# A change to a kernel

A Trainium2 kernel in raw Bass. Each change is traced through the code before it is run; then its result is given, and at the end why.

## The inputs

From the reference program:

~~~python
kernel_name = 'mk_xattn_ffn_d2_seqx_r8_9f516b'
~~~

The reference program's inputs, by name, type and shape:

~~~text
x: float32 [128, 64, 128]
ctx_1024: float32 [128, 64, 128]
L0_ffn_w1: float32 [512, 128]
L0_ffn_conv_w: float32 [512, 1, 3]
L0_ffn_conv_b: float32 [512]
L0_ffn_w2: float32 [128, 512]
L1_ffn_w1: float32 [512, 128]
L1_ffn_w2: float32 [128, 512]
~~~

## The kernel

This version passes the check below. Parts that the changes do not touch are left out, as marked.

~~~python
import concourse.bass as bass
from concourse import mybir
from contextlib import ExitStack
import numpy as np
F32 = mybir.dt.float32
F16 = mybir.dt.float16
ALU = mybir.AluOpType
ACT = mybir.ActivationFunctionType
AX = mybir.AxisListType
P = 128
NB, SEQ, D = 128, 64, 128
HID = 512
HEADS, HD = 16, 8
TILES = NB * SEQ // P
G = 4
NG = TILES // G
SPG = G * P // SEQ
CH = HID // P
SLOT = 32
VW = 2 * (2 * HD + 1)
AVN = 96
EPS = 1e-5
MAGIC = 1.5 * 2 ** 23
HALF_MAGIC = 1.5 * 2 ** 10
C_CREDIT = 1
HBANK = (1, 2, 6, 7)
BACK_LAG = {"B": 3, "D": 3}
LEAD = 2
CBUF = 4
def wait(eng, sem, count):
    if not (isinstance(count, int) and count <= 0):
        eng.wait_ge(sem, count)
def run_stages(eng, bodies, between, extra):
    names = list(bodies)
    if names[0] != "A":
        for i in sorted(extra):
            extra[i]()
    def one(s, i):
        bodies[s](i, i % CBUF)
        if s == "A" and i in extra:
            extra[i]()
    for k, s in enumerate(names):
        if k == 0:
            one(s, -2)
            one(s, -1)
        for i in range(LEAD):
            one(s, i)
        with eng.Fori(0, (NG - 2 * LEAD) // CBUF) as j:
            for u in range(LEAD, LEAD + CBUF):
                bodies[s](CBUF * j + u, u % CBUF)
        for i in range(NG - LEAD, NG):
            one(s, i)
        for i in range(LEAD):
            if k + 1 < len(names):
                bodies[names[k + 1]](i - LEAD, (i - LEAD) % CBUF)
            one(s, NG + i)
        if k + 1 < len(names):
            between(names[k + 1])
def there(i):
    return not isinstance(i, int) or 0 <= i < NG
def program(nc, x, ctx_, w1a, conv_w, conv_b, w2a, w1b, w2b, tab, pads, out, stages="ABCD"):
    es = ExitStack()
    def sb(name, shape, dt=F32):
        return es.enter_context(nc.sbuf_tensor(name, shape, dt))
    def sem(name):
        return es.enter_context(nc.semaphore(name))
# ... lines 67 to 69 left out
    with es:
        X = sb("X", [P, TILES, D])
# ... lines 72 to 75 left out
        ident16 = pad16[:, 2 * HEADS * SLOT:]
# ... lines 77 to 103 left out
        ctxb = sb("ctxb", [P, CBUF, G, D])
# ... lines 105 to 123 left out
        rb = sb("rb", [P, G, D])
        qr = sb("qr", [P, G, D])
        kr = sb("kr", [P, G, D])
        qp = sb("qp", [P, 2, G, HEADS, SLOT], F16)
        kp = sb("kp", [P, 2, G, HEADS, SLOT], F16)
        vx = sb("vx", [P, 2, G, HEADS // 2 * VW + AVN - VW])
        qT4 = sb("qT4", [P, 2, 4, P], F16)
        kbd = sb("kbd", [P, G, 4, 2, 4, SEQ], F16)
        q2T = sb("q2T", [P, 2, 4, P], F16)
        pT = sb("pT", [P, 2, 2 * HID])
        nm = sb("nm", [P, 2, HEADS])
        rden = sb("rden", [P, HEADS // 2, 2])
        O = sb("O", [P, 2, G, D])
        ps = es.enter_context(nc.psum_tensor("ps", [P, 8, 512], F32))
        def bank16(b):
            return ps[:, b, :].bitcast(F16)
        x_in = [sem(f"x_in{k}") for k in range(3)]
# ... lines 141 to 145 left out
        ln_chain = {s: sem(f"ln_chain_{s}") for s in stages}
        var_ready = {s: sem(f"var_ready_{s}") for s in stages}
        rstd_ready = {s: sem(f"rstd_ready_{s}") for s in stages}
        n_ready = {s: sem(f"n_ready_{s}") for s in stages}
        x_done = {s: sem(f"x_done_{s}") for s in stages}
        before = {s: stages[k - 1] if k else None for k, s in enumerate(stages)}
        def stage_start(eng, s):
            eng.wait_ge(x_done[before[s]], NG + (C_CREDIT if before[s] == "C" else 0))
# ... lines 154 to 161 left out
        c_ctx = [sem(f"c_ctx{c}") for c in range(CBUF)]
        c_rope, c_qr, c_kr = sem("c_rope"), sem("c_qr"), sem("c_kr")
        c_hiq, c_hik, c_lo = sem("c_hiq"), sem("c_hik"), sem("c_lo")
        c_qtr, c_ktr, c_qT, c_kT, c_kTa = sem("c_qtr"), sem("c_ktr"), sem("c_qT"), sem("c_kT"), sem("c_kTa")
        c_s1, c_max, c_m = sem("c_s1"), sem("c_max"), sem("c_m")
        c_q2tr, c_q2T, c_s2, c_exp, c_av = sem("c_q2tr"), sem("c_q2T"), sem("c_s2"), sem("c_exp"), sem("c_av")
        c_rden, c_o, c_mh, c_vx = sem("c_rden"), sem("c_o"), sem("c_mh"), sem("c_vx")
        block = es.enter_context(nc.Block())
        def xs(i):
            return X[:, bass.ds(i * G, G), :]
        def xt_(i, t):
            return X[:, bass.ds(i * G + t, 1), :].rearrange("p a d -> p (a d)")
        def nth(i, c):
            return (i - c) // CBUF + 1
        def later(i, t, d):
            return i + (t + d) // G, (t + d) % G
        @block.sync
        def _(sp):
            def x_load(k, lo, hi):
                sp.dma_start(X[:, lo * G:hi * G, :], xg[:, lo * G:hi * G, :]).then_inc(x_in[k], 16)
            def ctx_load(i, arrived):
                sp.dma_start(ctxb[:, i, :, :], cg[:, i * G:(i + 1) * G, :]).then_inc(arrived[i], 16)
            def ctx_ring(arrived, used):
                with sp.Fori(0, NG // CBUF - 1) as j:
                    for c in range(CBUF):
                        sp.wait_ge(used, CBUF * j + (c + 1))
                        sp.dma_start(ctxb[:, c, :, :], cg[:, bass.ds(j * (CBUF * G) + (CBUF + c) * G, G), :]).then_inc(arrived[c], 16)
# ... lines 189 to 219 left out
        def _(v):
            V = nc.vector
# ... lines 222 to 225 left out
            def weight_sums():
                v.wait_ge(sets, 1)
                v.wait_ge(w_in, 6 * 16)
                V.tensor_reduce(wsum[:, :], wall[:, :, :], AX.X, ALU.add, apply_absolute_value=True).then_inc(w_abs, 1)
# ... lines 230 to 251 left out
            def weight_conv():
                for hl in range(2):
                    for k in range(3):
                        for c in range(CH):
                            t = V.tensor_scalar(wk[:, hl, k, c, :], tern[:, 0, c * D:(c + 1) * D],
                                                cwhl[:, hl, c, k:k + 1], None, ALU.mult)
                t.then_inc(w_ready, 1)
            def ln_stats(s, i):
                wait(v, n_ready[s], i)
                if isinstance(i, int) and i < LEAD and before[s]:
                    v.wait_ge(x_done[before[s]], i + 1 + (C_CREDIT if before[s] == "C" else 0))
                if isinstance(i, int) and not before[s]:
                    for k in {0: [0], 2: [1], 3: [2]}.get(i, []):
                        v.wait_ge(x_in[k], 16)
                for t in range(G):
                    o = V.bn_stats(stats[:, t, :], xt_(i, t))
                o.then_inc(ln_chain[s], 1)
                v.wait_ge(ln_chain[s], 2 * i + 1)
                V.tensor_copy(spare[:, :], stats[:, 0, 0:1])
                for t in range(G):
                    o = V.bn_aggr(mv[:, t, :], stats[:, t, :])
                o.then_inc(ln_chain[s], 1)
                v.wait_ge(ln_chain[s], 2 * i + 2)
                V.tensor_scalar(nmean[:, :], mv[:, :, 0], -1.0, None, ALU.mult)
                V.tensor_scalar(veps[:, :], mv[:, :, 1], EPS, None, ALU.add).then_inc(var_ready[s], 1)
            def a_evac(i):
                v.wait_ge(a_ntr, i + 1)
                wait(v, a_x1, i)
                V.tensor_copy(nT[:, :, :], ps[:, 0, :].rearrange("p (t q) -> p t q", t=G)).then_inc(a_nT, 1)
            def a_body(i, c):
                if there(i + 2):
# ... lines 283 to 295 left out
            def ffn(s):
# ... lines 297 to 300 left out
                def in_abs(i, p):
                    v.wait_ge(n_ready[s], i + 1)
                    V.tensor_reduce(nabs[:, :], n[:, p, :, :], AX.X, ALU.max, apply_absolute_value=True).then_inc(w["q_chain"], 1)
                def scale_in(i, p):
                    v.wait_ge(w["q_chain"], qc * i + 1)
                    V.tensor_scalar(nabs[:, :], nabs[:, :], 1e-5, 1.0 / 127.0, ALU.max, ALU.mult).then_inc(w["q_chain"], 1)
                    v.wait_ge(w["q_chain"], qc * i + 2)
                    V.reciprocal(qs[:, :], nabs[:, :]).then_inc(w["q_chain"], 1)
                    if s == "D":
                        V.tensor_scalar(rsc[:, p, :], nabs[:, :], wscale[:, m1:m1 + 1], None, ALU.mult).then_inc(w["in_scale"], 1)
# ... lines 311 to 324 left out
                def hid_max(i, t):
                    T = 4 * i + t
                    v.wait_ge(w["hid_act"], T + 1)
                    V.tensor_reduce(habs[:, t:t + 1], h[:, t, :], AX.X, ALU.max, apply_absolute_value=True).then_inc(w["h_chain"], 1)
                def hid_scale(i, t):
                    T = 4 * i + t
                    v.wait_ge(w["h_chain"], 2 * T + 1)
                    V.tensor_scalar(hinv[:, t:t + 1], habs[:, t:t + 1], 1e-5, 1.0 / 127.0, ALU.max, ALU.mult).then_inc(w["h_chain"], 1)
                    v.wait_ge(w["h_chain"], 2 * T + 2)
                    V.reciprocal(hs[:, t:t + 1], hinv[:, t:t + 1]).then_inc(w["h_scale"], 1)
                def add_out(i, p):
                    v.wait_ge(w["o_done"], i + 1)
                    for t in range(G):
                        xt = xt_(i, t)
                        o = V.scalar_tensor_tensor(xt, ps[:, 4 + p, t * D:(t + 1) * D], hr[:, G * p + t:G * p + t + 1], xt, ALU.mult, ALU.add)
                    o.then_inc(x_done[s], 1)
                def body(i, c):
                    p = c % 2
                    if there(i - 2):
                        add_out(i - 2, p)
                    if there(i + 1):
                        in_abs(i + 1, 1 - p)
                        scale_in(i + 1, 1 - p)
                        quant_in(i + 1, 1 - p)
                    if there(i):
                        hid_max(i, 0)
                        hid_scale(i, 0)
                    if there(i):
                        hid_max(i, 1)
                        hid_scale(i, 1)
                    if there(i + 2):
                        ln_stats(s, i + 2)
                    if there(i):
                        hid_max(i, 2)
                        hid_scale(i, 2)
                    if there(i):
                        hid_max(i, 3)
                        hid_scale(i, 3)
                return body
            def c_stage():
                def evac_k(T, u):
                    v.wait_ge(c_ktr, T + 1)
                    wait(v, c_s2, T - 3)
                    for g_ in range(3):
                        rows = slice(SLOT * g_, SLOT * (g_ + 1))
                        o = V.tensor_copy(kbd[rows, u, :, :, g_, :].rearrange("p r b j -> p (r b) j"),
                                          bank16(4)[rows, 0:HID].rearrange("p (u j) -> p u j", j=SEQ))
                    o.then_inc(c_kT, 1)
                def maxima(T, p, t):
                    v.wait_ge(c_s1, T + 1)
                    V.tensor_reduce(nm[:, t % 2, :], ps[:, 0:2, :].rearrange("p a (u j) -> p (a u) j", j=SEQ),
                                    AX.X, ALU.max, negate=True).then_inc(c_max, 1)
                    v.wait_ge(c_max, T + 1)
                    V.tensor_copy(qp[:, p, t, :, 28], nm[:, t % 2, :]).then_inc(c_mh, 1)
                    v.wait_ge(c_mh, T + 1)
                    V.tensor_tensor(qp[:, p, t, :, 29], nm[:, t % 2, :], qp[:, p, t, :, 28], ALU.subtract).then_inc(c_m, 1)
                def normalise(T, p, t, i):
                    v.wait_ge(c_av, T + 1)
                    av = ps[:, 6, 0:HEADS // 2 * VW].rearrange("p (h b w) -> p h b w", h=HEADS // 2, b=2)
                    V.reciprocal(rden[:, :, :], av[:, :, :, 2 * HD]).then_inc(c_rden, 1)
                    if t == 0:
                        wait(v, x_done["C"], C_CREDIT + (i - 1))
                    v.wait_ge(c_rden, T + 1)
                    for b in range(2):
                        for hp in range(2):
                            src = slice(SEQ * hp, SEQ * (hp + 1))
                            o = V.tensor_tensor(
                                O[SEQ * b:SEQ * (b + 1), p, t, :].rearrange("p (h w d) -> p h w d", w=2, d=HD)[:, :, hp, :],
                                av[src, :, b, HD * hp:HD * (hp + 1)],
                                rden[src, :, b:b + 1].broadcast_to([SEQ, HEADS // 2, HD]), ALU.mult)
                    o.then_inc(c_o, 1)
                def body(i, c):
                    p = c % 2
                    for t in range(G):
                        T = G * i + t
                        if there(i - 1):
                            normalise(T - 4, 1 - p, t, i - 1)
                        g1_, t1 = later(i, t, 1)
                        if there(g1_):
                            evac_k(T + 1, t1)
                        if t == 0 and there(i + 2):
                            ln_stats("C", i + 2)
                        if there(i):
                            maxima(T, p, t)
                return body
            bodies = {s: a_body if s == "A" else c_stage() if s == "C" else ffn(s) for s in stages}
            run_stages(v, bodies, lambda s: stage_start(v, s), {-2: weight_sums, -1: weight_scales, 0: weight_ternary, 1: weight_conv,
                                                                17: lambda: v.wait_ge(zeros, 6)})
        @block.gpsimd
        def _(g):
            POOL = nc.gpsimd
            def power(s, i):
                g.wait_ge(var_ready[s], i + 1)
                POOL.tensor_tensor(rstd[:, :], veps[:, :], mhalf[:, :], ALU.pow).then_inc(rstd_ready[s], 1)
                g.wait_ge(rstd_ready[s], 2 * i + 1)
                POOL.tensor_tensor(nbias[:, :], nmean[:, :], rstd[:, :], ALU.mult).then_inc(rstd_ready[s], 1)
            def a_body(i, c):
                if there(i + 2):
                    power("A", i + 2)
            def ffn(s):
                w = f[s]
                lag = BACK_LAG[s]
                m2 = 1 if s == "B" else 3
                def low(i):
                    g.wait_ge(w["v_hi"], i + 1)
                    POOL.tensor_tensor(vhl[:, 1, :, :], vq[:, :, :], vhl[:, 0, :, :], ALU.subtract).then_inc(w["front"], 1)
                def quant_in(i, p):
                    g.wait_ge(w["in_scale"], i + 1)
                    wait(g, w["front_tr"], i)
                    POOL.tensor_tensor(spare2[:, :], qs[:, 0:1], qs[:, 0:1], ALU.mult)
                    for t in range(G):
                        o = POOL.tensor_scalar(vhl[:, 0, t, :], n[:, p, t, :], qs[:, t:t + 1], HALF_MAGIC, ALU.mult, ALU.add)
                    o.then_inc(w["front"], 1)
                def quant(i, t, p):
                    T = 4 * i + t
                    g.wait_ge(w["h_scale"], T + 1)
                    wait(g, w["h_tr"], T - 3)
                    POOL.tensor_tensor(hr[:, G * p + t:G * p + t + 1], hinv[:, t:t + 1], wscale[:, m2:m2 + 1], ALU.mult)
                    POOL.tensor_scalar(hq[:, t, :], h[:, t, :], hs[:, t:t + 1], HALF_MAGIC, ALU.mult, ALU.add).then_inc(w["h_q"], 1)
                def body(i, c):
                    p = c % 2
                    if there(i + 1):
                        if s == "B":
                            low(i + 1)
                        else:
                            quant_in(i + 1, 1 - p)
                    if there(i):
                        quant(i, 0, p)
                    if there(i):
                        quant(i, 1, p)
                    if there(i + 2):
                        power(s, i + 2)
                    if there(i):
                        quant(i, 2, p)
                        quant(i, 3, p)
                return body
            def c_stage():
                def rope(i, src, cos, sin):
                    def table(a):
                        return a.unsqueeze(1).broadcast_to([P, G, D])
                    POOL.tensor_tensor(ra[:, :, :], src, table(cos), ALU.mult)
                    for w in range(2):
                        for t in range(G):
                            s_ = src[:, t, :].rearrange("p (h w d) -> p h w d", w=2, d=HD // 2)[:, :, 1 - w, :]
                            t_ = sin.rearrange("p (h w d) -> p h w d", w=2, d=HD // 2)[:, :, w, :]
                            d_ = rb[:, t, :].rearrange("p (h w d) -> p h w d", w=2, d=HD // 2)[:, :, w, :]
                            o = POOL.tensor_tensor(d_, s_, t_, ALU.mult)
                    o.then_inc(c_rope, 1)
                def rope_q(i, p):
                    g.wait_ge(n_ready["C"], i + 1)
                    rope(i, n[:, p, :, :], cosq, sinq)
                    g.wait_ge(c_rope, 2 * i + 2)
                    wait(g, c_lo, 2 * i)
                    POOL.tensor_tensor(qr[:, :, :], ra[:, :, :], rb[:, :, :], ALU.add).then_inc(c_qr, 1)
                    g.wait_ge(c_qr, i + 1)
                def rope_k(i, c):
                    g.wait_ge(c_ctx[c], 16 * nth(i, c))
                    rope(i, ctxb[:, c, :, :], cosk, sink)
                    g.wait_ge(c_rope, 2 * i + 1)
                    wait(g, c_lo, 2 * i - 1)
                    POOL.tensor_tensor(kr[:, :, :], ra[:, :, :], rb[:, :, :], ALU.add).then_inc(c_kr, 1)
                    g.wait_ge(c_kr, i + 1)
                g.sem_inc(x_done["C"], C_CREDIT)
                def add(i, p):
                    g.wait_ge(c_o, 4 * i + 4)
                    POOL.tensor_tensor(xs(i), xs(i), O[:, p, :, :], ALU.add).then_inc(x_done["C"], 1)
                def low_k(i, p):
                    g.wait_ge(c_hik, i + 1)
                    POOL.tensor_tensor(kp[:, p, :, :, 16:24].rearrange("p t h d -> p (t h) d"), kr[:, :, :].rearrange("p t (h d) -> p (t h) d", d=HD),
                                       kp[:, p, :, :, 0:8].rearrange("p t h d -> p (t h) d"), ALU.subtract).then_inc(c_lo, 1)
                def low_q(i, p):
                    g.wait_ge(c_hiq, i + 1)
                    POOL.tensor_tensor(qp[:, p, :, :, 8:16].rearrange("p t h d -> p (t h) d"), qr[:, :, :].rearrange("p t (h d) -> p (t h) d", d=HD),
                                       qp[:, p, :, :, 0:8].rearrange("p t h d -> p (t h) d"), ALU.subtract).then_inc(c_lo, 1)
                def body(i, c):
                    p = c % 2
                    if there(i + 1):
                        low_k(i + 1, 1 - p)
                    if there(i + 2):
                        power("C", i + 2)
                        rope_k(i + 2, (c + 2) % CBUF)
                    if there(i + 1):
                        low_q(i + 1, 1 - p)
                    if there(i + 2):
                        rope_q(i + 2, p)
                    if there(i - 1):
                        add(i - 1, 1 - p)
                return body
            POOL.memset(spare2[:, :], 0.0)
            POOL.memset(mhalf[:, :], -0.5).then_inc(zeros, 1)
            g.wait_ge(zeros, 1)
            def zero_taps():
                POOL.memset(vT[:, :, :, :, :, :], 0.0).then_inc(zeros, 1)
            def zero_keys():
                POOL.memset(kbd[:, :, :, :, :, :], 0.0).then_inc(zeros, 1)
            def value_constants():
                POOL.memset(vx[:, :, :, :], 0.0).then_inc(zeros, 1)
                g.wait_ge(zeros, 4)
                for b in range(2):
                    POOL.memset(vx[SEQ * b:SEQ * (b + 1), :, :, 0:HEADS // 2 * VW].rearrange(
                        "p a t (h w) -> p (a t) h w", w=VW)[:, :, :, b * (2 * HD + 1) + 2 * HD], 1.0).then_inc(zeros, 1)
                g.wait_ge(zeros, 6)
# ... lines 527 to 529 left out
        def _(a):
            S = nc.scalar
# ... lines 532 to 537 left out
            def ln_apply(s, i, p):
                a.wait_ge(rstd_ready[s], 2 * i + 2)
                for t in range(G):
                    o = S.activation(n[:, p, t, :], xt_(i, t), ACT.Identity, bias=nbias[:, t:t + 1], scale=rstd[:, t:t + 1])
                o.then_inc(n_ready[s], 1)
# ... lines 543 to 554 left out
            def ffn(s):
                w = f[s]
                lag = BACK_LAG[s]
                taps = 3 if s == "B" else 1
                def front(i, p, tap):
                    a.wait_ge(w["front_tr"], i + 1)
                    if s == "B":
                        src = bank16(0).rearrange("p (b q) -> p b q", q=SEQ)
                        dst = vT[:, p, tap, :, :, :].rearrange("p a b q -> p (a b) q")
                        o = S.copy(dst[:, :, max(1 - tap, 0):SEQ + min(1 - tap, 0)],
                                   src[:, :, max(tap - 1, 0):SEQ + min(tap - 1, 0)])
                    else:
                        o = S.activation(qT[:, p, :, :], bank16(0)[:, 0:HID].rearrange("p (t q) -> p t q", t=G), ACT.Copy, bias=-HALF_MAGIC)
                    o.then_inc(w["front_T"], 1)
                def act(i, t, p):
                    T = 4 * i + t
                    a.wait_ge(w["hid"], T + 1)
                    wait(a, w["h_q"], T - 3)
                    if s == "B":
                        S.activation(h[:, t, :], ps[:, HBANK[t], :], ACT.Silu, scale=wscale[:, 0:1]).then_inc(w["hid_act"], 1)
                    else:
                        S.activation(h[:, t, :], ps[:, HBANK[t], :], ACT.Gelu, scale=rsc[:, p, t:t + 1]).then_inc(w["hid_act"], 1)
                def back(T, k):
                    a.wait_ge(w["h_tr"], T + 1)
                    S.activation(hqT[:, k, :, :], bank16(3)[:, k * HID:(k + 1) * HID].rearrange("p (c q) -> p c q", c=CH), ACT.Copy, bias=-HALF_MAGIC).then_inc(w["h_T"], 1)
                def body(i, c):
                    p = c % 2
                    for t in range(G):
                        T = G * i + t
                        if t == 3 and there(i + 1):
                            for tap in range(min(taps, 2)):
                                front(i + 1, 1 - p, tap)
                        if there(i):
                            act(i, t, p)
                        if t == 3 and there(i + 1) and s == "B":
                            front(i + 1, 1 - p, 2)
                        if there(later(i, t, -lag)[0]):
                            back(T - lag, (t - lag) % 2)
                        if t == 3 and there(i + 2):
                            ln_apply(s, i + 2, p)
                return body
            def c_stage():
                def high_q(i, p):
                    a.wait_ge(c_qr, i + 1)
                    wait(a, c_q2tr, 4 * (i - 1))
                    q3 = qr[:, :, :].rearrange("p t (h d) -> p (t h) d", d=HD)
                    qd = qp[:, p, :, :, :].rearrange("p t h s -> p (t h) s")
                    S.copy(qd[:, :, 0:8], q3)
                    S.copy(qd[:, :, 16:24], q3).then_inc(c_hiq, 1)
                def high_k(i, p):
                    a.wait_ge(c_kr, i + 1)
                    wait(a, c_ktr, 4 * (i - 1))
                    k3 = kr[:, :, :].rearrange("p t (h d) -> p (t h) d", d=HD)
                    kd = kp[:, p, :, :, :].rearrange("p t h s -> p (t h) s")
                    S.copy(kd[:, :, 0:8], k3)
                    S.copy(kd[:, :, 8:16], k3).then_inc(c_hik, 1)
                def values(i, p, c, b):
                    if b == 0:
                        a.wait_ge(c_kr, i + 1)
                        wait(a, c_av, 4 * (i - 1))
                    if True:
                        for t in range(G):
                            rows = slice(SEQ * b, SEQ * (b + 1))
                            w = 2 * HD + 1
                            o = S.copy(vx[rows, p, t, 0:HEADS // 2 * VW].rearrange("p (h w) -> p h w", w=VW)[:, :, b * w:b * w + 2 * HD],
                                       ctxb[rows, c, t, :].rearrange("p (h w) -> p h w", w=2 * HD))
                    if b == 1:
                        o.then_inc(c_vx, 1)
                def evac_k(T, u):
                    a.wait_ge(c_ktr, T + 1)
                    wait(a, c_s2, T - 3)
                    S.copy(kbd[3 * SLOT:, u, :, :, 3, :].rearrange("p r b j -> p (r b) j"),
                           bank16(4)[3 * SLOT:, 0:HID].rearrange("p (u j) -> p u j", j=SEQ)).then_inc(c_kTa, 1)
                def evac_q(T, k):
                    a.wait_ge(c_qtr, T + 1)
                    wait(a, c_s1, T - 1)
                    S.copy(qT4[:, k, :, :].rearrange("p r q -> p (r q)"), bank16(7)[:, 0:HID]).then_inc(c_qT, 1)
                def evac_q2(T, k):
                    a.wait_ge(c_q2tr, T + 1)
                    wait(a, c_s2, T - 1)
                    S.copy(q2T[:, k, :, :].rearrange("p r q -> p (r q)"), bank16(5)[:, 0:HID]).then_inc(c_q2T, 1)
                def exps(T, k):
                    a.wait_ge(c_s2, T + 1)
                    wait(a, c_av, T - 1)
                    S.activation(pT[:, k, :].rearrange("p (g q) -> p g q", g=2), ps[:, 2:4, :], ACT.Exp).then_inc(c_exp, 1)
                def body(i, c):
                    p = c % 2
                    for t in range(G):
                        T = G * i + t
                        g1_, t1 = later(i, t, 1)
                        if there(g1_):
                            evac_k(T + 1, t1)
                            evac_q(T + 1, t1 % 2)
                        if there(later(i, t, -1)[0]):
                            evac_q2(T - 1, (t - 1) % 2)
                        if there(later(i, t, -2)[0]):
                            exps(T - 2, t % 2)
                        if there(i + 1):
                            if t == 0:
                                high_k(i + 1, 1 - p)
                            if t == 1:
                                high_q(i + 1, 1 - p)
                            if t >= 2:
                                values(i + 1, 1 - p, (c + 1) % CBUF, t - 2)
                        if t == 1 and there(i + 2):
                            ln_apply("C", i + 2, p)
                return body
            def weight_evac():
                a.wait_ge(w_tr, 1)
                for b in range(3):
                    S.copy(convT[:, :, :, :].rearrange("p a k n -> p (a k n)")[:, b * 1024:(b + 1) * 1024], bank16(4 + b))
                S.copy(wT[:, 0:2, :].rearrange("p a n -> p (a n)"), bank16(7))
                S.copy(wT[:, 2, :], bank16(2)[:, 0:HID]).then_inc(w_ev, 1)
                a.wait_ge(zeros, 6)
                a.wait_ge(slots_in, 2 * 2 * G * 16)
# ... lines 670 to 672 left out
        def _(t_):
            T_ = nc.tensor
            t_.wait_ge(tab_in, 16)
            def weight_total():
                t_.wait_ge(sets, 1)
                t_.wait_ge(w_abs, 1)
                T_.matmul(ps[:, 7, 0:4], ones[:, :], wsum[:, :], start=True, stop=True).then_inc(w_tot, 1)
# ... lines 680 to 691 left out
            def last_weight_transposes():
                for c in range(CH):
                    o = T_.transpose(bank16(2)[:, c * P:(c + 1) * P], tern[:, 3, c * P:(c + 1) * P], ident16)
                o.then_inc(w_tr, 1)
            def weights_there():
                t_.wait_ge(w_ev, 1)
                t_.wait_ge(bias_in, 16)
# ... lines 699 to 723 left out
            def ffn(s):
# ... lines 725 to 728 left out
                def front(i, p):
                    t_.wait_ge(w["front"], i + 1)
                    wait(t_, w["front_T"], taps * i)
                    for hl in range(2 if s == "B" else 1):
                        for t in range(G):
                            o = T_.transpose(bank16(0)[:, (hl * G + t) * P:(hl * G + t + 1) * P], vhl[:, hl, t, :], ident16)
                    o.then_inc(w["front_tr"], 1)
                def hidden(i, t, p):
                    T = 4 * i + t
# ... lines 738 to 753 left out
                def tr_back(T, t):
                    k = t % 2
                    t_.wait_ge(w["h_q"], T + 1)
                    wait(t_, w["h_T"], T - 1)
                    for c in range(CH):
                        o = T_.transpose(bank16(3)[:, (k * CH + c) * P:(k * CH + c + 1) * P], hq[:, t, c * P:(c + 1) * P], ident16)
                    o.then_inc(w["h_tr"], 1)
# ... lines 761 to 770 left out
                def body(i, c):
                    p = c % 2
                    for t in range(G):
                        T = G * i + t
                        if there(i):
                            hidden(i, t, p)
                        g3, t3 = later(i, t, -lag - 1)
                        if there(g3):
                            mm2(T - lag - 1, t3, g3, p if t > lag else 1 - p)
                        g2, t2 = later(i, t, -lag)
                        if there(g2):
                            tr_back(T - lag, t2)
                        if t == 2 and there(i + 1):
                            front(i + 1, 1 - p)
                return body
            def c_stage():
                def tr(src, bank, p, t, done):
                    for r in range(4):
                        o = T_.transpose(bank16(bank)[:, r * P:(r + 1) * P], src[:, p, t, 4 * r:4 * r + 4, :].rearrange("p h s -> p (h s)"), ident16)
                    o.then_inc(done, 1)
                def tr_kq(T, p, t, i):
                    if t == 0:
                        t_.wait_ge(c_lo, 2 * i + 2)
                    wait(t_, c_kT, T)
                    wait(t_, c_kTa, T)
                    tr(kp, 4, p, t, c_ktr)
                    wait(t_, c_qT, T)
                    tr(qp, 7, p, t, c_qtr)
                def s1(T, k, t):
                    t_.wait_ge(c_kT, T + 1)
                    t_.wait_ge(c_kTa, T + 1)
                    t_.wait_ge(c_qT, T + 1)
                    wait(t_, c_max, T)
                    for r in range(4):
                        for b in range(2):
                            c = slice(SEQ * b, SEQ * (b + 1))
                            o = T_.matmul(ps[c, r // 2, (r % 2) * 4 * SEQ:(r % 2 + 1) * 4 * SEQ], qT4[:, k, r, c],
                                          kbd[:, t, r, b, :, :].rearrange("p h j -> p (h j)"), start=True, stop=True)
                    o.then_inc(c_s1, 1)
                def tr_q2(T, p, t):
                    t_.wait_ge(c_m, T + 1)
                    wait(t_, c_q2T, T)
                    tr(qp, 5, p, t, c_q2tr)
                def s2(T, k, t):
                    t_.wait_ge(c_q2T, T + 1)
                    wait(t_, c_exp, T)
                    for r in range(4):
                        for b in range(2):
                            c = slice(SEQ * b, SEQ * (b + 1))
                            for h_ in range(4):
                                at = ((r % 2) * 4 + h_) * SEQ
                                o = T_.matmul(ps[c, 2 + r // 2, at:at + SEQ], kbd[:, t, r, b, h_, :], q2T[:, k, r, c],
                                              start=True, stop=True)
                    o.then_inc(c_s2, 1)
                def av(T, k, p, t):
                    t_.wait_ge(c_exp, T + 1)
                    wait(t_, c_o, T)
                    for q in range(HEADS // 2):
                        o = T_.matmul(ps[:, 6, q * VW:q * VW + AVN], pT[:, k, q * P:(q + 1) * P], vx[:, p, t, q * VW:q * VW + AVN],
                                      start=True, stop=True)
                    o.then_inc(c_av, 1)
                def body(i, c):
                    p = c % 2
                    for t in range(G):
                        T = G * i + t
                        if there(i):
                            s1(T, t % 2, t)
                        g1_, t1 = later(i, t, 1)
                        if there(g1_):
                            tr_kq(T + 1, p if t1 else 1 - p, t1, g1_)
                        gm, tm = later(i, t, -1)
                        if there(gm):
                            tr_q2(T - 1, p if t else 1 - p, tm)
                        gm, tm = later(i, t, -2)
                        if there(gm):
                            s2(T - 2, t % 2, tm)
                        gm, tm = later(i, t, -3)
                        if there(gm):
                            if tm == 0:
                                t_.wait_ge(c_vx, gm + 1)
                            av(T - 3, tm % 2, p if t == 3 else 1 - p, tm)
                return body
# ... lines 853 to 855 left out
def constants():
# ... lines 857 to 861 left out
    cos = np.tile(np.cos(emb), (2, HEADS)).astype(f4)
    sin = np.tile(np.sin(emb) * sign, (2, HEADS)).astype(f4)
# ... lines 864 to 868 left out
    hi = b.astype(f2)
    lo = (b - hi.astype(f4)).astype(f2)
# ... lines 871 to 878 left out
_INS = ["x", "ctx_1024", "L0_ffn_w1", "L0_ffn_conv_w", "L0_ffn_conv_b", "L0_ffn_w2", "L1_ffn_w1", "L1_ffn_w2"]
def kernel(**inputs):
# ... lines 881 to 885 left out
    for name, a in [(m, np.ascontiguousarray(inputs[m])) for m in _INS] + [("rope_tables", tab), ("operand_pads", pads)]:
        arrays[f"in_{name}"] = a
        args.append(nc.dram_tensor(f"in_{name}", a.shape, mybir.dt.from_np(a.dtype), kind="ExternalInput").ap())
    args.append(nc.dram_tensor("out_0", (NB, SEQ, D), F32, kind="ExternalOutput").ap())
# ... lines 890 to 892 left out
~~~

## The check

Each version is built for the chip and then run in the instruction-level simulator with its race detector on. The run must end, and the outputs must be finite and agree with the reference within bounds. A version can fail by a data race, a semaphore race, a deadlock, NaN or inf, wrong values, a read of memory that it has not written, or a refusal by the build. The simulator fills memory that was never written with NaN and refuses most reads of bytes that still belong to an earlier tile.

## Change 1, to the kernel above

~~~diff
--- before.py
+++ after.py
@@ -127,9 +127,8 @@
         qp = sb("qp", [P, 2, G, HEADS, SLOT], F16)
         kp = sb("kp", [P, 2, G, HEADS, SLOT], F16)
         vx = sb("vx", [P, 2, G, HEADS // 2 * VW + AVN - VW])
-        qT4 = sb("qT4", [P, 2, 4, P], F16)
+        qqT = sb("qqT", [P, 2, 2, 4, P], F16)
         kbd = sb("kbd", [P, G, 4, 2, 4, SEQ], F16)
-        q2T = sb("q2T", [P, 2, 4, P], F16)
         pT = sb("pT", [P, 2, 2 * HID])
         nm = sb("nm", [P, 2, HEADS])
         rden = sb("rden", [P, HEADS // 2, 2])
@@ -162,9 +161,9 @@
         c_ctx = [sem(f"c_ctx{c}") for c in range(CBUF)]
         c_rope, c_qr, c_kr = sem("c_rope"), sem("c_qr"), sem("c_kr")
         c_hiq, c_hik, c_lo = sem("c_hiq"), sem("c_hik"), sem("c_lo")
-        c_qtr, c_ktr, c_qT, c_kT, c_kTa = sem("c_qtr"), sem("c_ktr"), sem("c_qT"), sem("c_kT"), sem("c_kTa")
+        c_qtr, c_ktr, c_qqT, c_kT, c_kTa = sem("c_qtr"), sem("c_ktr"), sem("c_qqT"), sem("c_kT"), sem("c_kTa")
         c_s1, c_max, c_m = sem("c_s1"), sem("c_max"), sem("c_m")
-        c_q2tr, c_q2T, c_s2, c_exp, c_av = sem("c_q2tr"), sem("c_q2T"), sem("c_s2"), sem("c_exp"), sem("c_av")
+        c_s2, c_exp, c_av = sem("c_s2"), sem("c_exp"), sem("c_av")
         c_rden, c_o, c_mh, c_vx = sem("c_rden"), sem("c_o"), sem("c_mh"), sem("c_vx")
         block = es.enter_context(nc.Block())
         def xs(i):
@@ -256,16 +255,19 @@
                             t = V.tensor_scalar(wk[:, hl, k, c, :], tern[:, 0, c * D:(c + 1) * D],
                                                 cwhl[:, hl, c, k:k + 1], None, ALU.mult)
                 t.then_inc(w_ready, 1)
-            def ln_stats(s, i):
-                wait(v, n_ready[s], i)
-                if isinstance(i, int) and i < LEAD and before[s]:
-                    v.wait_ge(x_done[before[s]], i + 1 + (C_CREDIT if before[s] == "C" else 0))
-                if isinstance(i, int) and not before[s]:
-                    for k in {0: [0], 2: [1], 3: [2]}.get(i, []):
-                        v.wait_ge(x_in[k], 16)
-                for t in range(G):
+            def ln_sums(s, i, tiles):
+                if 0 in tiles:
+                    wait(v, n_ready[s], i)
+                    if isinstance(i, int) and i < LEAD and before[s]:
+                        v.wait_ge(x_done[before[s]], i + 1 + (C_CREDIT if before[s] == "C" else 0))
+                    if isinstance(i, int) and not before[s]:
+                        for k in {0: [0], 2: [1], 3: [2]}.get(i, []):
+                            v.wait_ge(x_in[k], 16)
+                for t in tiles:
                     o = V.bn_stats(stats[:, t, :], xt_(i, t))
-                o.then_inc(ln_chain[s], 1)
+                if G - 1 in tiles:
+                    o.then_inc(ln_chain[s], 1)
+            def ln_moments(s, i):
                 v.wait_ge(ln_chain[s], 2 * i + 1)
                 V.tensor_copy(spare[:, :], stats[:, 0, 0:1])
                 for t in range(G):
@@ -274,6 +276,9 @@
                 v.wait_ge(ln_chain[s], 2 * i + 2)
                 V.tensor_scalar(nmean[:, :], mv[:, :, 0], -1.0, None, ALU.mult)
                 V.tensor_scalar(veps[:, :], mv[:, :, 1], EPS, None, ALU.add).then_inc(var_ready[s], 1)
+            def ln_stats(s, i):
+                ln_sums(s, i, range(G))
+                ln_moments(s, i)
             def a_evac(i):
                 v.wait_ge(a_ntr, i + 1)
                 wait(v, a_x1, i)
@@ -370,18 +375,20 @@
                         o = V.tensor_copy(kbd[rows, u, :, :, g_, :].rearrange("p r b j -> p (r b) j"),
                                           bank16(4)[rows, 0:HID].rearrange("p (u j) -> p u j", j=SEQ))
                     o.then_inc(c_kT, 1)
-                def maxima(T, p, t):
+                def maxima(T, t):
                     v.wait_ge(c_s1, T + 1)
                     V.tensor_reduce(nm[:, t % 2, :], ps[:, 0:2, :].rearrange("p a (u j) -> p (a u) j", j=SEQ),
                                     AX.X, ALU.max, negate=True).then_inc(c_max, 1)
+                def maxima_high(T, p, t):
                     v.wait_ge(c_max, T + 1)
                     V.tensor_copy(qp[:, p, t, :, 28], nm[:, t % 2, :]).then_inc(c_mh, 1)
+                def maxima_low(T, p, t):
                     v.wait_ge(c_mh, T + 1)
                     V.tensor_tensor(qp[:, p, t, :, 29], nm[:, t % 2, :], qp[:, p, t, :, 28], ALU.subtract).then_inc(c_m, 1)
+                def inverse_sums(T, t):
+                    v.wait_ge(c_av, T + 1)
+                    V.reciprocal(rden[:, :, :], values_out(t)[:, :, :, 2 * HD]).then_inc(c_rden, 1)
                 def normalise(T, p, t, i):
-                    v.wait_ge(c_av, T + 1)
-                    av = ps[:, 6, 0:HEADS // 2 * VW].rearrange("p (h b w) -> p h b w", h=HEADS // 2, b=2)
-                    V.reciprocal(rden[:, :, :], av[:, :, :, 2 * HD]).then_inc(c_rden, 1)
                     if t == 0:
                         wait(v, x_done["C"], C_CREDIT + (i - 1))
                     v.wait_ge(c_rden, T + 1)
@@ -390,22 +397,33 @@
                             src = slice(SEQ * hp, SEQ * (hp + 1))
                             o = V.tensor_tensor(
                                 O[SEQ * b:SEQ * (b + 1), p, t, :].rearrange("p (h w d) -> p h w d", w=2, d=HD)[:, :, hp, :],
-                                av[src, :, b, HD * hp:HD * (hp + 1)],
+                                values_out(t)[src, :, b, HD * hp:HD * (hp + 1)],
                                 rden[src, :, b:b + 1].broadcast_to([SEQ, HEADS // 2, HD]), ALU.mult)
                     o.then_inc(c_o, 1)
+                def values_out(t):
+                    return ps[:, 6 + t % 2, 0:HEADS // 2 * VW].rearrange("p (h b w) -> p h b w", h=HEADS // 2, b=2)
                 def body(i, c):
                     p = c % 2
                     for t in range(G):
                         T = G * i + t
-                        if there(i - 1):
-                            normalise(T - 4, 1 - p, t, i - 1)
                         g1_, t1 = later(i, t, 1)
                         if there(g1_):
                             evac_k(T + 1, t1)
-                        if t == 0 and there(i + 2):
-                            ln_stats("C", i + 2)
                         if there(i):
-                            maxima(T, p, t)
+                            maxima(T, t)
+                        if there(i - 1):
+                            inverse_sums(T - 4, t)
+                        if there(i):
+                            maxima_high(T, p, t)
+                        if there(i - 1):
+                            normalise(T - 4, 1 - p, t, i - 1)
+                        if there(i):
+                            maxima_low(T, p, t)
+                        if there(i + 2):
+                            if t < 2:
+                                ln_sums("C", i + 2, (2 * t, 2 * t + 1))
+                            if t == 2:
+                                ln_moments("C", i + 2)
                 return body
             bodies = {s: a_body if s == "A" else c_stage() if s == "C" else ffn(s) for s in stages}
             run_stages(v, bodies, lambda s: stage_start(v, s), {-2: weight_sums, -1: weight_scales, 0: weight_ternary, 1: weight_conv,
@@ -463,12 +481,10 @@
                     def table(a):
                         return a.unsqueeze(1).broadcast_to([P, G, D])
                     POOL.tensor_tensor(ra[:, :, :], src, table(cos), ALU.mult)
+                    def part(a, w):
+                        return a.rearrange("p t (h w d) -> p t h w d", w=2, d=HD // 2)[:, :, :, w, :]
                     for w in range(2):
-                        for t in range(G):
-                            s_ = src[:, t, :].rearrange("p (h w d) -> p h w d", w=2, d=HD // 2)[:, :, 1 - w, :]
-                            t_ = sin.rearrange("p (h w d) -> p h w d", w=2, d=HD // 2)[:, :, w, :]
-                            d_ = rb[:, t, :].rearrange("p (h w d) -> p h w d", w=2, d=HD // 2)[:, :, w, :]
-                            o = POOL.tensor_tensor(d_, s_, t_, ALU.mult)
+                        o = POOL.tensor_tensor(part(rb[:, :, :], w), part(src, 1 - w), part(table(sin), w), ALU.mult)
                     o.then_inc(c_rope, 1)
                 def rope_q(i, p):
                     g.wait_ge(n_ready["C"], i + 1)
@@ -499,14 +515,12 @@
                 def body(i, c):
                     p = c % 2
                     if there(i + 1):
+                        rope_q(i + 1, 1 - p)
                         low_k(i + 1, 1 - p)
-                    if there(i + 2):
-                        power("C", i + 2)
-                        rope_k(i + 2, (c + 2) % CBUF)
-                    if there(i + 1):
                         low_q(i + 1, 1 - p)
                     if there(i + 2):
-                        rope_q(i + 2, p)
+                        rope_k(i + 2, (c + 2) % CBUF)
+                        power("C", i + 2)
                     if there(i - 1):
                         add(i - 1, 1 - p)
                 return body
@@ -596,7 +610,7 @@
             def c_stage():
                 def high_q(i, p):
                     a.wait_ge(c_qr, i + 1)
-                    wait(a, c_q2tr, 4 * (i - 1))
+                    wait(a, c_qtr, 4 * (i - 1) + 2)
                     q3 = qr[:, :, :].rearrange("p t (h d) -> p (t h) d", d=HD)
                     qd = qp[:, p, :, :, :].rearrange("p t h s -> p (t h) s")
                     S.copy(qd[:, :, 0:8], q3)
@@ -608,31 +622,26 @@
                     kd = kp[:, p, :, :, :].rearrange("p t h s -> p (t h) s")
                     S.copy(kd[:, :, 0:8], k3)
                     S.copy(kd[:, :, 8:16], k3).then_inc(c_hik, 1)
-                def values(i, p, c, b):
-                    if b == 0:
-                        a.wait_ge(c_kr, i + 1)
-                        wait(a, c_av, 4 * (i - 1))
-                    if True:
-                        for t in range(G):
-                            rows = slice(SEQ * b, SEQ * (b + 1))
-                            w = 2 * HD + 1
-                            o = S.copy(vx[rows, p, t, 0:HEADS // 2 * VW].rearrange("p (h w) -> p h w", w=VW)[:, :, b * w:b * w + 2 * HD],
-                                       ctxb[rows, c, t, :].rearrange("p (h w) -> p h w", w=2 * HD))
-                    if b == 1:
-                        o.then_inc(c_vx, 1)
+                def values(i, p, c):
+                    a.wait_ge(c_kr, i + 1)
+                    wait(a, c_av, G * (i - 1))
+                    for b in range(2):
+                        rows = slice(SEQ * b, SEQ * (b + 1))
+                        w = 2 * HD + 1
+                        o = S.copy(vx[rows, p, :, 0:HEADS // 2 * VW].rearrange("p t (h w) -> p t h w", w=VW)[:, :, :, b * w:b * w + 2 * HD],
+                                   ctxb[rows, c, :, :].rearrange("p t (h w) -> p t h w", w=2 * HD))
+                    o.then_inc(c_vx, 1)
                 def evac_k(T, u):
                     a.wait_ge(c_ktr, T + 1)
                     wait(a, c_s2, T - 3)
                     S.copy(kbd[3 * SLOT:, u, :, :, 3, :].rearrange("p r b j -> p (r b) j"),
                            bank16(4)[3 * SLOT:, 0:HID].rearrange("p (u j) -> p u j", j=SEQ)).then_inc(c_kTa, 1)
-                def evac_q(T, k):
-                    a.wait_ge(c_qtr, T + 1)
-                    wait(a, c_s1, T - 1)
-                    S.copy(qT4[:, k, :, :].rearrange("p r q -> p (r q)"), bank16(7)[:, 0:HID]).then_inc(c_qT, 1)
-                def evac_q2(T, k):
-                    a.wait_ge(c_q2tr, T + 1)
-                    wait(a, c_s2, T - 1)
-                    S.copy(q2T[:, k, :, :].rearrange("p r q -> p (r q)"), bank16(5)[:, 0:HID]).then_inc(c_q2T, 1)
+                def evac_qq(T, k, q, q2):
+                    a.wait_ge(c_qtr, T + 2)
+                    wait(a, c_s1, T)
+                    wait(a, c_s2, T - 2)
+                    lo, hi = 0 if q else 1, 2 if q2 else 1
+                    S.copy(qqT[:, k, lo:hi, :, :].rearrange("p a r q -> p (a r q)"), bank16(5)[:, lo * HID:hi * HID]).then_inc(c_qqT, 1)
                 def exps(T, k):
                     a.wait_ge(c_s2, T + 1)
                     wait(a, c_av, T - 1)
@@ -644,9 +653,9 @@
                         g1_, t1 = later(i, t, 1)
                         if there(g1_):
                             evac_k(T + 1, t1)
-                            evac_q(T + 1, t1 % 2)
-                        if there(later(i, t, -1)[0]):
-                            evac_q2(T - 1, (t - 1) % 2)
+                        gm = later(i, t, -1)[0]
+                        if there(g1_) or there(gm):
+                            evac_qq(T, (t + 1) % 2, there(g1_), there(gm))
                         if there(later(i, t, -2)[0]):
                             exps(T - 2, t % 2)
                         if there(i + 1):
@@ -654,9 +663,9 @@
                                 high_k(i + 1, 1 - p)
                             if t == 1:
                                 high_q(i + 1, 1 - p)
-                            if t >= 2:
-                                values(i + 1, 1 - p, (c + 1) % CBUF, t - 2)
-                        if t == 1 and there(i + 2):
+                            if t == 2:
+                                values(i + 1, 1 - p, (c + 1) % CBUF)
+                        if t == 3 and there(i + 2):
                             ln_apply("C", i + 2, p)
                 return body
             def weight_evac():
@@ -784,49 +793,51 @@
                             front(i + 1, 1 - p)
                 return body
             def c_stage():
-                def tr(src, bank, p, t, done):
+                def tr(src, bank, half, p, t, done):
                     for r in range(4):
-                        o = T_.transpose(bank16(bank)[:, r * P:(r + 1) * P], src[:, p, t, 4 * r:4 * r + 4, :].rearrange("p h s -> p (h s)"), ident16)
-                    o.then_inc(done, 1)
-                def tr_kq(T, p, t, i):
+                        o = T_.transpose(bank16(bank)[:, half * HID + r * P:half * HID + (r + 1) * P], src[:, p, t, 4 * r:4 * r + 4, :].rearrange("p h s -> p (h s)"), ident16)
+                    if done:
+                        o.then_inc(done, 1)
+                def tr_k(T, p, t, i):
                     if t == 0:
                         t_.wait_ge(c_lo, 2 * i + 2)
+                        if isinstance(i, int) and i == 0 and before["C"]:
+                            stage_start(t_, "C")
                     wait(t_, c_kT, T)
                     wait(t_, c_kTa, T)
-                    tr(kp, 4, p, t, c_ktr)
-                    wait(t_, c_qT, T)
-                    tr(qp, 7, p, t, c_qtr)
+                    tr(kp, 4, 0, p, t, c_ktr)
+                def tr_q(T, p, t, done):
+                    tr(qp, 5, 0, p, t, done)
+                def tr_q2(T, p, t, done):
+                    t_.wait_ge(c_m, T + 1)
+                    tr(qp, 5, 1, p, t, done)
                 def s1(T, k, t):
                     t_.wait_ge(c_kT, T + 1)
                     t_.wait_ge(c_kTa, T + 1)
-                    t_.wait_ge(c_qT, T + 1)
+                    t_.wait_ge(c_qqT, T + 1)
                     wait(t_, c_max, T)
                     for r in range(4):
                         for b in range(2):
                             c = slice(SEQ * b, SEQ * (b + 1))
-                            o = T_.matmul(ps[c, r // 2, (r % 2) * 4 * SEQ:(r % 2 + 1) * 4 * SEQ], qT4[:, k, r, c],
+                            o = T_.matmul(ps[c, r // 2, (r % 2) * 4 * SEQ:(r % 2 + 1) * 4 * SEQ], qqT[:, k, 0, r, c],
                                           kbd[:, t, r, b, :, :].rearrange("p h j -> p (h j)"), start=True, stop=True)
                     o.then_inc(c_s1, 1)
-                def tr_q2(T, p, t):
-                    t_.wait_ge(c_m, T + 1)
-                    wait(t_, c_q2T, T)
-                    tr(qp, 5, p, t, c_q2tr)
                 def s2(T, k, t):
-                    t_.wait_ge(c_q2T, T + 1)
+                    t_.wait_ge(c_qqT, T + 3)
                     wait(t_, c_exp, T)
                     for r in range(4):
                         for b in range(2):
                             c = slice(SEQ * b, SEQ * (b + 1))
                             for h_ in range(4):
                                 at = ((r % 2) * 4 + h_) * SEQ
-                                o = T_.matmul(ps[c, 2 + r // 2, at:at + SEQ], kbd[:, t, r, b, h_, :], q2T[:, k, r, c],
+                                o = T_.matmul(ps[c, 2 + r // 2, at:at + SEQ], kbd[:, t, r, b, h_, :], qqT[:, k, 1, r, c],
                                               start=True, stop=True)
                     o.then_inc(c_s2, 1)
                 def av(T, k, p, t):
                     t_.wait_ge(c_exp, T + 1)
-                    wait(t_, c_o, T)
+                    wait(t_, c_o, T - 1)
                     for q in range(HEADS // 2):
-                        o = T_.matmul(ps[:, 6, q * VW:q * VW + AVN], pT[:, k, q * P:(q + 1) * P], vx[:, p, t, q * VW:q * VW + AVN],
+                        o = T_.matmul(ps[:, 6 + k, q * VW:q * VW + AVN], pT[:, k, q * P:(q + 1) * P], vx[:, p, t, q * VW:q * VW + AVN],
                                       start=True, stop=True)
                     o.then_inc(c_av, 1)
                 def body(i, c):
@@ -836,11 +847,15 @@
                         if there(i):
                             s1(T, t % 2, t)
                         g1_, t1 = later(i, t, 1)
+                        gm, tm = later(i, t, -1)
                         if there(g1_):
-                            tr_kq(T + 1, p if t1 else 1 - p, t1, g1_)
-                        gm, tm = later(i, t, -1)
+                            tr_k(T + 1, p if t1 else 1 - p, t1, g1_)
+                        if there(g1_) or there(gm):
+                            wait(t_, c_qqT, T + 1)
+                        if there(g1_):
+                            tr_q(T + 1, p if t1 else 1 - p, t1, None if there(gm) else c_qtr)
                         if there(gm):
-                            tr_q2(T - 1, p if t else 1 - p, tm)
+                            tr_q2(T - 1, p if t else 1 - p, tm, c_qtr)
                         gm, tm = later(i, t, -2)
                         if there(gm):
                             s2(T - 2, t % 2, tm)
~~~

### Trace

1. The diff, in order.
   - `qT4` and `q2T` become `qqT` [P,2,2,4,P] F16.
   - `c_qT`, `c_q2T` and `c_q2tr` go; `c_qqT` comes.
   - Vector: `ln_stats` splits into `ln_sums` and `ln_moments`. `maxima` splits in three. `inverse_sums` leaves `normalise`. `values_out` reads bank 6 + t%2. The C body is reordered.
   - Pool: `rope` uses one instruction per half. `rope_q(i+1)` moves to the head of the body, and `power` follows `rope_k`.
   - Scalar: `high_q` waits on `c_qtr`, `values` uses two wide copies, `evac_qq` reads both halves of bank 5, and `ln_apply` moves to t == 3.
   - Tensor: `tr_k` writes bank 4, with an added `stage_start(t_, "C")`. `tr_q` and `tr_q2` write bank 5. `s1` and `s2` wait on `c_qqT`. `av` writes bank 6 + k with `c_o` at T - 1.

2. Space and shape of `qqT`. Per partition it takes 2*2*4*128*2 = 4096 bytes. The two old buffers took 2048 each, so there is no growth. Bank 5 as F16 holds 1024 elements, and halves [0:512] and [512:1024] fill it exactly.

3. Does `c_qtr` match its waits? Step T = -1 has only g1: `tr_q(0)` increments, giving 1. T = 0 has g1 but no gm: `tr_q(1)` gives 2. T = 1 has both: `tr_q(2)` with None, then `tr_q2(0)` gives 3. After step T the value is T + 2. T = 63 and T = 64 each add one through `tr_q2`, ending at 66. `a.wait_ge(c_qtr, T + 2)` matches at every step, since matmuls complete in order (the Trainium skill, TensorE page).

4. Does `c_qqT` match? `evac_qq` runs for T = -1..64, so the value after step T is T + 2. `s1(T)` needs the q half copied at step T-1, value T+1, and waits for that. `s2(T)` needs q2 of T, copied at step T+1, value T+3, and waits for that. Before bank 5 is overwritten at step T, `wait(t_, c_qqT, T + 1)` covers the copy of step T-1.

5. Reuse of `qqT` slots: at step T=10 slot 1 takes q of 11 and q2 of 9. The last readers are `s1(9)`, count 10 = T, and `s2(7)`, count 8 = T-2. Both waits are printed.

6. `av(T)` with two banks: bank 6 + T%2 was last read by `normalise(T-2)`, whose increment makes `c_o` T-1. `wait(t_, c_o, T - 1)` names that value. `values_out(t)` for tile T-4 has the same parity as t.

7. Pool order. Body -2 has `rope_k(0)`, making `c_rope` 1. Body -1 has `rope_q(0)`, making 2 and waiting for 2; then `low_k(0)` and `low_q(0)` bring `c_lo` to 2; then `rope_k(1)` makes 3 and waits for 3. Its `c_lo` wait is 2*1-1 = 1, the value after `low_k(0)`. The operands are legal.

8. `high_q(i)` overwrites `qp` of group i-2. Its last reader is `tr_q2(4(i-1)-1)` at step 4(i-1), value 4(i-1)+2, which is the wait. `ln_apply("C", i+2)` overwrites `n[:, p]`, last read by `rope_q(i)`. Scalar's `high_q(i)` has already waited `c_qr` at i + 1, closing it.

9. The maxima chain: `maxima_high` waits `c_max` T+1, `maxima_low` waits `c_mh` T+1, and `normalise` waits `c_rden` T+1. Each same-engine read after write has its semaphore. The two `values` copies cover the same columns as the eight old ones, and the increment sits on the last.

10. The new wait at the B to C boundary. `tr_k` with t == 0, i == 0 calls `stage_start(t_, "C")`, that is `eng.wait_ge(x_done[before[s]], NG + ...)`. NG = 64/4 = 16, and `before["C"]` is "B", so the wait is `x_done["B"] >= 16` with no credit. This call sits ahead of `tr(kp, 4, 0, p, t, c_ktr)`, and `later(-1, 3, 1)` gives (0, 0), a Python int, so the wait is emitted for tile 0.

11. Who makes `x_done["B"]` reach 16? `add_out(i - 2, p)` in Vector's ffn body increments once per group: `o.then_inc(x_done[s], 1)`. Group 14 falls in body 16 and group 15 in body 17.

12. Vector's order at the boundary, from `run_stages`, in the last `for i in range(LEAD)`:
   - i = 0: `bodies["C"](-2)`, then `one("B", 16)`, with `add_out(14)`. `x_done["B"]` becomes 15.
   - i = 1: `bodies["C"](-1)`, then `one("B", 17)`, with `add_out(15)`. `x_done["B"]` would become 16.

13. Does C body -1 on Vector need anything from `tr_k(0)`? At t = 3, T = -1, g1_ = 0 is there, so `evac_k(0, 0)` is issued with `v.wait_ge(c_ktr, 1)`. The only increment of `c_ktr` to 1 is on the transposes of `tr_k(0)`, which stand behind the wait of step 10.

14. So Tensor needs `x_done["B"]` at 16 while it holds 15. Vector holds at `c_ktr >= 1`, with `add_out(15)` behind that wait in its own stream. Neither can advance.

15. Could another increment break the cycle? Only `C_CREDIT` adds an extra one, and it goes to `x_done["C"]`. Tensor finishes its B work in body 16 (`mm2` for tiles 60 to 63, since T - 4 with T up to 67), so matmul results are not what is missing. The missing event is Vector's own `add_out(15)`. Some of `ffn`, including `mm2`, is left out, but `add_out` and its place in the body are printed.

16. Was this absent before? The old `tr_kq` waited only for `c_lo`, `c_kT`, `c_kTa` and `c_qT`, so Vector's `evac_k(0)` could be met before body 17 of B. The new wait concerns bank 5, which `add_out(15)` reads as `ps[:, 4 + 1, ...]`, yet it also stands ahead of the bank 4 transpose that Vector needs first.

17. Weighing: steps 2 to 9 close on counts. Steps 10 to 15 form a cycle independent of timing, met at the first entry to stage C. The forecast is that the run stops there, Tensor on `x_done["B"]` and Vector on `c_ktr`: a deadlock.

Verdict before the run: it deadlocks (chance of passing: 3 in 100).

### Result

The version deadlocked.

~~~text
DeadlockException: Deadlock detected!
simulate(): machine quiescent with 34 timeline(s) still parked — deadlock:
  core 0 I-10345: parked on SemWait { wait: SyncWait { sync_type: semaphore, id: 201, ant_name: Some("c_vx"), wait_mode: sem_ge_reg, wait_value: None, wait_reg: Some("SP_tmp_154") }, receive_overhead_ns: 0 }
  core 0 I-1618: parked on SemWait { wait: SyncWait { sync_type: semaphore, id: 188, ant_name: Some("c_ktr"), wait_mode: sem_ge_imm, wait_value: Some(1), wait_reg: None }, receive_overhead_ns: 7 }
  core 0 I-3741: parked on SemWait { wait: SyncWait { sync_type: semaphore, id: 134, ant_name: Some("x_done_B"), wait_mode: sem_ge_imm, wait_value: Some(16), wait_reg: None }, receive_overhead_ns: 8 }
  core 0 I-5072: parked on SemWait { wait: SyncWait { sync_type: semaphore, id: 188, ant_name: Some("c_ktr"), wait_mode: sem_ge_imm, wait_value: Some(1), wait_reg: None }, receive_overhead_ns: 8 }
[cut]
~~~

## Trying a fix

Steps 10 to 14 hold: I-3741 is parked on x_done_B at 16, I-1618 and I-5072 on c_ktr at 1; the list is cut. A repair gates each bank by its reader: bank 4 after add_out(14), count 15; bank 5, just before tr_q(0), after add_out(15), count 16.

~~~diff
--- before.py
+++ after.py
@@ -803,5 +803,5 @@
                         t_.wait_ge(c_lo, 2 * i + 2)
                         if isinstance(i, int) and i == 0 and before["C"]:
-                            stage_start(t_, "C")
+                            t_.wait_ge(x_done[before["C"]], NG - 1)
                     wait(t_, c_kT, T)
                     wait(t_, c_kTa, T)
@@ -854,4 +854,6 @@
                             wait(t_, c_qqT, T + 1)
                         if there(g1_):
+                            if isinstance(g1_, int) and g1_ == 0 and t1 == 0 and before["C"]:
+                                stage_start(t_, "C")
                             tr_q(T + 1, p if t1 else 1 - p, t1, None if there(gm) else c_qtr)
                         if there(gm):
~~~

Vector passes add_out(14) before C body -1, so the count 15 releases tr_k(0). Then evac_k(0) passes and add_out(15) supplies 16 for tr_q(0). The bank 4 wait must stay, because the reordered Pool body reaches c_lo 2 without power(1), which earlier ordered add_out(14). The counts of stage C close on the printed lines. The risk is a second fault in stage C or at the left-out entry to D, which the deadlock kept from running. Chance of passing: 85 in 100.

The patched version failed with a data race.

~~~text
RaceCondition: Single-core race (core 0)
WRITE(rden) without proper synchronization with prior op READ(rden) which is DVE instruction #974, but this WRITE is only synchronized with DVE instructions through #973.
Prior Instruction I-1694 : DVE TensorTensor wait:S[c_rden]>=1 out=[dt.float32@O_set:[[1024, 64], [16, 8], [1, 8]]] in=[dt.float32@ps_set+3072:[[4096, 64], [34, 8], [1, 8]], dt.float32@rden_set:[[16, 64], [2, 8], [0, 8]]] op=AluOpType.mult 
Current Instruction I-1711 : DVE Reciprocal wait:S[c_av]>=2 out=[dt.float32@rden_set:[[16, 128], [1, 16]]] in=[dt.float32@ps_set+3600:[[4096, 128], [17, 16]]]  update:S[c_rden]++1
~~~

### A second try, on top of the first

The deadlock is gone and a race it hid now shows. I-1711 is inverse_sums for tile 1, waiting c_av at 2; it overwrites rden, which I-1694, the first multiply of normalise for tile 0 (DVE instruction #974), reads. Vector is known finished only through #973, which is maxima_high, by the c_mh wait of maxima_low. Formerly av(T) waited c_o at T, so c_av at T + 1 also covered normalise(T - 1). Change 1 relaxed that wait to T - 1 for two PSUM banks but kept one rden. A repair that keeps one `rden` must put normalise(T - 1) before the reciprocal of T: a c_o wait at T in inverse_sums does so, needs no SBUF and leaves av its two banks. The other reuses in stage C keep a covering wait.

~~~diff
--- before.py
+++ after.py
@@ -388,4 +388,5 @@
                 def inverse_sums(T, t):
                     v.wait_ge(c_av, T + 1)
+                    wait(v, c_o, T)
                     V.reciprocal(rden[:, :, :], values_out(t)[:, :, :, 2 * HD]).then_inc(c_rden, 1)
                 def normalise(T, p, t, i):
~~~

After normalise(T - 1) c_o is T, and that increment sits on its last multiply, so all four reads of rden are finished before the reciprocal. The increment stands earlier in Vector's own stream, so the wait cannot lock. At tile 0 the count is 0 and the wait is skipped at the first use or passes at once. What remains is a later fault, mainly at the entry to stage D, where lines are left out. Chance of passing: 85 in 100.

The patched version passed the check.

The run confirms the two boundary waits and the `c_o` wait together; no run tested either boundary count alone, and the patched version was not run on a chip. That the bank 4 wait "must stay" is argued from printed lines, with `mm2` left out. The patch cures both faults and keeps change 1. The first try's sentence that the counts of stage C close was too broad, because the overwrite of `rden` had no covering wait. An `rden` indexed by tile parity is another place to mend.

## Why change 1 failed

The rule comes from the code: an in-order stream cannot pass its own wait. A chip would hang too (not run); the Trainium skill's page on debugging hangs names unsatisfiable semaphore waits as a cause.

Before the change `tr_kq` had no wait for `x_done["B"]`. Its bank 4 write followed `add_out(14)` through Pool's `power(1)`, which came before `low_q(0)` and waited for Vector's `var_ready["C"]`. The first bank 5 transpose, `tr_q2(0)`, waited for `c_m`, which Vector raises after `add_out(15)`.

The second fault has its own rule, shown by the race detector: between compute instructions of Vector, an overwrite must be ordered after the completion of the earlier reads, and standing later in the same engine's stream does not supply that. When `av` gained a second bank, its relaxed `c_o` wait stayed sufficient for the banks but not for the single `rden`, which had depended on the same wait.

The trace in hindsight. Steps 12 to 14 decided the deadlock and hold. The counts recompute: `c_qtr` and `c_qqT` are T + 2 after step T and end at 66, `c_rope` is 3 after `rope_k(1)`, and `mm2` reaches tiles 60 to 63 in B body 16. Step 15 leaned on left-out `mm2`, but only for a side remark. Step 16 tied the new wait to bank 5 alone, though `add_out(14)` reads bank 4. Step 6 checked the relaxed `c_o` wait for the two banks and step 9 checked reads after writes; neither asked about the overwrite of the single `rden`, so step 17 was too broad in saying that steps 2 to 9 close.

To carry over. When a wait for the whole previous stage is added ahead of work that overlaps that stage, list each engine's interleaved order at the boundary and check that the last increment it needs is not behind a wait for that work. When a wait is relaxed because one buffer is doubled, check every other buffer that the old count protected.
